# A change to a kernel

A Trainium2 kernel in raw Bass. Each change is traced through the code before it is run; then its result is given, and at the end why.

## The inputs

The reference program's inputs, by name, type and shape:

~~~text
x: float32 [16, 256, 256]
ctx_1024: float32 [16, 120, 256]
g_xattn: float32 [1]
g_ffn: float32 [1]
L0_xattn_pe: float32 [512, 64]
L0_xattn_W_in: float32 [256, 256]
L0_xattn_b_in: float32 [256]
L0_xattn_g_ln: float32 [256]
L0_xattn_beta_ln: float32 [256]
L0_xattn_Wp1: float32 [64, 320]
L0_xattn_bp1: float32 [320]
L0_xattn_Wp2: float32 [320, 256]
L0_xattn_bp2: float32 [256]
L0_xattn_a: float32 [1]
L0_xattn_g1: float32 [256]
L0_xattn_be1: float32 [256]
L0_xattn_W1a: float32 [256, 512]
L0_xattn_b1a: float32 [512]
L0_xattn_W1b: float32 [512, 256]
L0_xattn_b1b: float32 [256]
L0_xattn_g2: float32 [256]
L0_xattn_be2: float32 [256]
L0_xattn_W2a: float32 [256, 512]
L0_xattn_b2a: float32 [512]
L0_xattn_W2b: float32 [512, 256]
L0_xattn_b2b: float32 [256]
L0_ffn_Wm: float32 [256, 256]
L0_ffn_bm: float32 [256]
L0_ffn_expert_emb: float32 [32, 16]
L0_ffn_W1: float32 [16, 32, 128]
L0_ffn_b1: float32 [16, 128]
L0_ffn_W2: float32 [16, 128, 32]
L0_ffn_b2: float32 [16, 32]
L0_ffn_Wo: float32 [256, 256]
L0_ffn_bo: float32 [256]
~~~

## The kernel

This version passes the check below. Parts that the changes do not touch are left out, as marked.

~~~python
import itertools
from contextlib import ExitStack
import numpy as np
import concourse.bass as bass
from concourse import mybir
ALU = mybir.AluOpType
ACT = mybir.ActivationFunctionType
AX = mybir.AxisListType
F32 = mybir.dt.float32
F16 = mybir.dt.float16
NB = 8
NC = 32
CH = 8
L = 316
K2 = 60
SL = CH * 256
TR = 5
SC = 64.0
EPS = 1e-5
BIG = -1e30
NH = 3
N = 256
C_G1, C_BE1, C_B1A, C_G2, C_BE2, C_B2A, C_BM = 0, 2, 4, 8, 10, 12, 16
C_BP1, C_BP2, C_A, C_GX, C_GF, C_B2 = 18, 21, 23, 24, 25, 26
C_N = 42
R_BIN, R_GLN, R_BLN, R_B1B, R_B2B, R_BO = range(6)
THREE = ("hh", "hl", "lh")
UPTO = {2: 5, 3: 9, 4: 13, 5: 17, 6: 21, 7: 25, 8: 32}
WT_AT = {10: 5, 25: 6, 41: 7}
LG_AT = 26
def turn2(b):
    return 8 if b == 0 else 7 + 2 * b
def turn3(b):
    return 10 + 2 * b if b < 7 else 23
def chunks(s):
    return range(UPTO.get(s - 1, 0), UPTO.get(s, 0))
def transposer_uses():
    out = [("conv", NC - 1, 0), ("flip", NC - 1, 0)]
    for s in range(NB):
        out += [("turn", turn2(s), k) for k in range(2)]
        if s >= 4:
            out.append(("wt", s - 4, 0))
        if s >= 2:
            out += [("head", s - 2, g) for g in range(2)]
        if s >= 1:
            out += [("turn", turn3(s - 1), k) for k in range(2)]
    out += [("wt", 4, 0), ("head", 6, 0), ("head", 6, 1), ("turn", 23, 0), ("turn", 23, 1), ("head", 7, 0), ("head", 7, 1)]
    return out
def output_uses():
    out = []
    for n in range(N + 1):
        if n in WT_AT:
            out.append(("wt", WT_AT[n]))
        if n == LG_AT:
            out.append(("lg", 7))
        if n >= 1:
            out.append(("down", n - 1))
        if n >= 32 and n % 32 in (4, 7, 10, 13):
            out.append(("fin", 4 * (n // 32 - 1) + (n % 32 - 4) // 3))
    return out + [("fin", 28 + t) for t in range(4)]
def flamingo_kernel(nc, xd, ctxT, peT, wp1, wp2, win, w1a, w1b, w2a, w2b, wm, wo,
                    ew1, ew2, eb, cols, rows, ident, ramp, tvec, ones, out):
    with ExitStack() as ctx:
        def sb(name, cols_, dt=F32):
            return ctx.enter_context(nc.sbuf_tensor(name, [128, cols_], dt))
        def sem(name):
            return ctx.enter_context(nc.semaphore(name))
        XR = sb("XR", 8192)
        DC = sb("DC", 8192)
        RA = sb("RA", 16384)
        WK = sb("WK", 11264)
        W1 = {h: sb("W1" + h, 2048, F16) for h in "hl"}
        W2 = {h: sb("W2" + h, 2048, F16) for h in "hl"}
        WM = {h: sb("WM" + h, 512, F16) for h in "hl"}
        WO = {h: sb("WO" + h, 512, F16) for h in "hl"}
        EB = {h: sb("EB" + h, 64, F16) for h in "hl"}
        EW1 = sb("EW1", 2048, F16)
        EW2 = sb("EW2", 512)
        CV = sb("CV", C_N)
        BR = sb("BR", 512, F16)
        RB = sb("RB", 256)
        ON = sb("ON", 128, F16)
        ID = sb("ID", 128)
        RMP = sb("RMP", 512)
        SM = sb("SM", 512)
        PT = ctx.enter_context(nc.psum_tensor("PT", [128, 1024], F32))
        PA = ctx.enter_context(nc.psum_tensor("PA", [128, 2048], F32))
        PB = ctx.enter_context(nc.psum_tensor("PB", [128, 1024], F32))
        wpd = nc.dram_tensor("wpd", [2, 2, 256 * L], F16, kind="Internal")
        RZ = W2["l"][:, 0:1536].bitcast(F32)
        RVS = WK[0:33, 10240:10752]
        GX, GF, GXS, GFS = SM[:, 2:3], SM[:, 3:4], SM[:, 4:5], SM[:, 5:6]
        XS = [WK[:, 1024 * i:1024 * i + 1024] for i in range(2)]
        hid = RA[:, 2112:3648]
        wnd = RA[:, 3648:4160]
        whf = RA[:, 4160:6688].rearrange("p (k a n) -> p k a n", k=2, a=2)[:, :, :, 0:L]
        whs = {h: RA[:, 6688 + 632 * i:6688 + 632 * (i + 1)].bitcast(F16).rearrange("p (k a n) -> p k a n", k=2, a=2)
               for i, h in enumerate("hl")}
        ZH = RA[:, 10240:12288].bitcast(F16).rearrange("p (b d) -> p b d", b=16)
        ZL = RA[:, 12288:14336].bitcast(F16).rearrange("p (b d) -> p b d", b=16)
        zf = DC[:, 3840:7936]
        zst, zmv = SM[:, 16:112], SM[:, 112:144]
        zr, nm = SM[:, 144:160], SM[:, 304:320]
        zf3 = zf[0:120].rearrange("p (b n) -> p b n", b=16)
        XN0 = [RA[:, 14336:15360], RA[:, 15360:16384], WK[:, 10240:11264]]
        XN = WK[:, 2048:3072]
        XT = [{h: WK[:, 3072 + 1024 * i + 512 * j:3072 + 1024 * i + 512 * j + 512].bitcast(F16)
               for j, h in enumerate("hl")} for i in range(2)]
        XF = [WK[:, 5120 + 512 * k:5632 + 512 * k] for k in range(2)]
        S = {h: WK[:, 6144 + 1024 * j:6144 + 1024 * j + 1024].bitcast(F16) for j, h in enumerate("hl")}
        SF = [WK[:, 8192 + 512 * i:8192 + 512 * i + 512] for i in range(4)]
        SMX = WK[:, 10240:11264]
        CO = [RMP, EW2]
        WSP = DC
        DC4 = DC[:, :].rearrange("p (b h d) -> p h d b", b=16, h=2)
        CS, CF = PT[:, 0:512], PT[:, 512:1024]
        TS = RA[:, :].bitcast(F16).rearrange("p (h n) -> p h n", h=8)
        SXA = W1["h"][:, :].bitcast(F32)
        SXB = W1["l"][:, :].bitcast(F32)
        RX, RQ, RF = SXA[:, 512:1024], SXB[:, 0:512], SXB[:, 512:1024]
        RD, RG, WH = SXA[:, 0:512], SMX[:, 0:512], SMX[:, 512:1024]
        rm, rs_, rm2, rr, rm0 = (SM[:, 320 + 32 * i:352 + 32 * i] for i in range(5))
        HB = [WK[:, 2048 * i:2048 * i + 2048] for i in range(NH)]
        WB = [WK[:, 6144 + 512 * i:6144 + 512 * i + 512] for i in range(2)] + [
            DC[:, 1024 * i + 512:1024 * i + 1024] for i in (2, 3)]
        PR = [WK[:, 7168:7680], WK[:, 7680:8192], DC[:, 4608:5120]]
        AC = [WK[:, 8192 + 512 * i:8192 + 512 * i + 512] for i in range(2)]
        CM = {h: WK[:, 9216 + 512 * j:9216 + 512 * j + 512].bitcast(F16) for j, h in enumerate("hl")}
        OB = [DC[:, 1024 * i + 512:1024 * i + 1024] for i in range(2)]
        PRE = [PA[:, 0:1024], PA[:, 1024:2048], PT[:, :]]
        pt_list = transposer_uses()
        pt_at = {u: i for i, u in enumerate(pt_list)}
        po_list = output_uses()
        po_at = {u: i for i, u in enumerate(po_list)}
        def pt(kind, i, k):
            if kind == "turn" and i < NB:
                return PA[:, 512 * k:512 * k + 512]
            i = pt_at[kind, i, k] % 2
            return PT[:, 512 * i:512 * i + 512]
        def po(*use):
            i = po_at[use] % 2
            return PB[:, 512 * i:512 * i + 512]
        def row(i):
            return RZ[:, 256 * i:256 * i + 256]
        def col(i):
            return CV[:, i:i + 1]
        def slot(c):
            return RA[:, (c % TR) * SL:(c % TR + 1) * SL].bitcast(F16)
        def heads_of(b):
            return {h: WSP[:, 1024 * b + 512 * j:1024 * b + 512 * j + 512].bitcast(F16) for j, h in enumerate("hl")}
        def iteration(n):
            return n // 32, n // 16 % 2, n % 16
        l_x = [[sem(f"l_x{k}{i}") for i in range(2)] for k in range(2)]
        l_h, l_cv, l_w1a, l_h2, l_id, l_z = (sem("l_" + n) for n in ("h", "cv", "w1a", "h2", "id", "z"))
        l_rv, l_w1, l_w2, l_w3, l_one, l_bo = (sem("l_" + n) for n in ("rv", "w1", "w2", "w3", "one", "bo"))
        s_wp = sem("s_wp")
        l_T = [sem(f"l_T{i}") for i in range(TR)]
        s_ts = [sem(f"s_ts{b}") for b in range(NB)]
        s_out = [sem(f"s_out{u}") for u in range(2)]
        p_hid, p_tap, p_ctx, p_turn, p_l1, p_l2 = (sem("p_" + n) for n in ("hid", "tap", "ctx", "turn", "l1", "l2"))
        p_conv, p_flip, p_head, p_lg, p_wt = (sem("p_" + n) for n in ("conv", "flip", "head", "lg", "wt"))
        p_up, p_down, p_fin = (sem("p_" + n) for n in ("up", "down", "fin"))
        a_tanh, a_w1h, a_hid, a_ea, a_wnd, a_br = (sem("a_" + n) for n in ("tanh", "w1h", "hid", "ea", "wnd", "br"))
        a_zn, a_zh, a_w2h, a_wm, a_wo, a_eb, a_ew = (sem("a_" + n) for n in ("zn", "zh", "w2h", "wm", "wo", "eb", "ew"))
        a_hi, a_turn, a_silu, a_co, a_hh, a_head = (sem("a_" + n) for n in ("hi", "turn", "silu", "co", "hh", "head"))
        a_exp, a_wt, a_gelu = (sem("a_" + n) for n in ("exp", "wt", "gelu"))
        v_gs, v_w1l, v_ea, v_tap, v_whs, v_ctx = (sem("v_" + n) for n in ("gs", "w1l", "ea", "tap", "whs", "ctx"))
        v_zst, v_zag, v_zep, v_znm, v_zn, v_zgb = (sem("v_" + n) for n in ("zst", "zag", "zep", "znm", "zn", "zgb"))
        v_zl, v_dc, v_x0, v_cs = (sem("v_" + n) for n in ("zl", "dc", "x0", "cs"))
        v_rv, v_br, v_w2l, v_wm, v_wo, v_eb, v_ew = (sem("v_" + n) for n in ("rv", "br", "w2l", "wm", "wo", "eb", "ew"))
        v_st, v_ag, v_ep, v_nm = (sem("v_" + n) for n in ("st", "ag", "ep", "nm"))
        v_out, v_gate, v_sum, v_max, v_rd, v_rt = (sem("v_" + n) for n in ("out", "gate", "sum", "max", "rd", "rt"))
        v_sh, v_mul, v_cm, v_fin = (sem("v_" + n) for n in ("sh", "mul", "cm", "fin"))
        g_half, g_zero, g_one, g_zpow, g_pow = (sem("g_" + n) for n in ("half", "zero", "one", "zpow", "pow"))
        g_lo, g_slo, g_gate, g_hlo = (sem("g_" + n) for n in ("lo", "slo", "gate", "hlo"))
        g_bo, g_xo, g_ac, g_cm = (sem("g_" + n) for n in ("bo", "xo", "ac", "cm"))
        def pt_freed(kind, i, k):
            return {"turn": (a_turn, 2 * i + k + 1), "conv": (a_co, i + 1), "flip": (v_dc, i + 1),
                    "head": (a_head, 2 * i + k + 1), "wt": (a_wt, i + 1)}[kind]
        def po_freed(kind, i):
            return {"down": (v_mul, i + 1), "fin": (v_fin, i + 1), "wt": (a_wt, i + 1), "lg": (v_rd, i + 1)}[kind]
        def xt_freed(t):
            if t < 8:
                return p_l1, 4 * t + 4
            for b in range(NB):
                if t == turn2(b):
                    return p_l1, 4 * (8 + b) + 4
                if t == turn3(b):
                    return p_head, 2 * b + 2
        def gated(b):
            return (v_gate, b + 1) if b < 2 else (g_gate, b - 1)
        def summed(n):
            b, g, e = iteration(n)
            return (g_ac, 15 * (n // 16) + e) if e else (v_mul, n + 1)
        def ew_mixed():
            return v_ew, 2
        def sync_program(sp):
            def load_x(key, b):
                sp.dma_start(XS[b % 2].rearrange("p (t n) -> p t n", t=4),
                             xd[512 * b:512 * b + 512, :].rearrange("(t p) n -> p t n", p=128)).then_inc(l_x[key][b % 2], 16)
            def load_T(c):
                if c < TR:
                    sp.wait_ge(s_wp, 64)
                else:
                    sp.wait_ge(p_conv, c - TR + 1)
                for a in range(2):
                    for i in range(2):
                        src = bass.AP(tensor=wpd, offset=(2 * a + i) * 256 * L + c * CH * L, ap=[[1, K2], [L, CH], [1, 256]])
                        sp.dma_start(slot(c)[a * K2:(a + 1) * K2, i * SL:(i + 1) * SL].rearrange("p (d n) -> p d n", n=256),
                                     src).then_inc(l_T[c % TR], 16)
            def by_part(w):
                return w.rearrange("(k p) n -> p k n", p=128)
# ... lines 213 to 218 left out
            sp.dma_start(RA[:, 1600:2112], tvec).then_inc(l_h2, 16)
            sp.dma_start(DC[:, 0:3840], ctxT).then_inc(l_z, 16)
            sp.dma_start(XR[:, 7168:7680], by_part(win)).then_inc(l_z, 16)
            sp.dma_start(RZ[:, :], rows[:, 0:768]).then_inc(l_z, 16)
# ... lines 223 to 227 left out
            for i, h in enumerate("hl"):
                sp.wait_ge(v_whs, i + 1)
                for a in range(2):
                    sp.dma_start(wpd.ap()[a, i, :].rearrange("(k p n) -> p k n", k=2, n=L),
                                 whs[h][:, :, a, :]).then_inc(s_wp, 16)
            sp.wait_ge(v_x0, 1)
# ... lines 234 to 247 left out
                    sp.wait_ge(v_x0, s + 1)
                    load_x(0, s + 2)
                for c in chunks(s):
                    if c + TR < NC:
                        load_T(c + TR)
                if s == NB - 1:
                    for b in range(2):
                        sp.wait_ge(v_x0, 7 + b)
                        load_x(1, b)
            sp.wait_ge(p_conv, NC)
            sp.wait_ge(v_out, NB)
            sp.dma_start(TS[96:98, :, :], ones.rearrange("p (h n) -> p h n", h=8)).then_inc(l_one, 16)
            sp.wait_ge(p_flip, NC)
            sp.dma_start(EW2[:, :], ew2).then_inc(l_w3, 16)
            sp.dma_start(RMP[:, :], ramp).then_inc(l_w3, 16)
            def spread_heads(b):
                ht = heads_of(b)
                sp.wait_ge(a_hh, 2 * b + 2)
                sp.wait_ge(g_hlo, 2 * b + 2)
                for q in range(4):
                    for r in range(3):
                        sp.dma_start(TS[32 * r:32 * r + 32, q:8:4, 512 * b:512 * b + 512],
                                     ht["hhl"[r]][32 * q:32 * q + 32, :].rearrange("p (g n) -> p g n", g=2)).then_inc(s_ts[b], 16)
            for s in range(NB):
                if s >= 1 and s + 1 < NB:
                    sp.wait_ge(v_out, 8 + s)
                    load_x(1, s + 1)
                if s >= 2:
                    spread_heads(s - 2)
            spread_heads(6)
            spread_heads(7)
            for b in range(NB):
                for u in range(2):
                    sp.wait_ge(v_fin, 4 * b + 2 * u + 2)
                    r0 = 512 * b + 256 * u
                    sp.dma_start(out[r0:r0 + 256, :].rearrange("(t p) n -> p t n", p=128),
                                 OB[u].rearrange("p (t n) -> p t n", t=2)).then_inc(s_out[u], 16)
            for u in range(2):
                sp.wait_ge(s_out[u], 16 * NB)
        def tensor_program(pe):
            def take_pt(*use):
                i = pt_at[use]
                if i >= 2:
                    pe.wait_ge(*pt_freed(*pt_list[i - 2]))
                return pt(*use)
            def take_po(*use):
                i = po_at[use]
                if i >= 2:
                    pe.wait_ge(*po_freed(*po_list[i - 2]))
                return po(*use)
            def taps_hidden():
                pe.wait_ge(l_h, 32)
                for n in range(3):
                    m = 128 if n < 2 else 64
                    pe.matmul(PA[0:m, 512 * n:512 * n + 512], RA[0:64, 512 + 128 * n:512 + 128 * n + m], RA[0:64, 0:512],
                              start=True, stop=True).then_inc(p_hid, 1)
            def taps(d):
                pe.wait_ge(a_hid, 3)
                pe.wait_ge(l_h2, 48)
                for k in range(3):
                    m = 128 if k < 2 else 64
                    a = pe.matmul(PB[:, 512 * d:512 * d + 512], RA[0:m, 832 + 256 * k + 128 * d:832 + 256 * k + 128 * d + 128],
                                  hid[0:m, 512 * k:512 * k + 512], start=(k == 0), stop=(k == 2))
                a.then_inc(p_tap, 1)
            def context(p):
                q0 = 2 * (p % 2)
                pe.wait_ge(l_z, 48)
                if p < 2:
                    pe.wait_ge(a_hid, 3)
                else:
                    pe.wait_ge(v_ctx, p - 1)
                for b in range(4):
                    bb = 4 * p + b
                    for k in range(2):
                        a = pe.matmul(PA[0:120, 512 * q0 + 256 * b:512 * q0 + 256 * b + 256],
                                      DC[:, 1920 * k + 120 * bb:1920 * k + 120 * bb + 120],
                                      XR[:, 7168 + 256 * k:7168 + 256 * k + 256], start=(k == 0), stop=(k == 1))
                a.then_inc(p_ctx, 1)
            def turn(t, src):
                for k in range(2):
                    if t >= NB:
                        bank = take_pt("turn", t, k)
                    else:
                        bank = pt("turn", t, k)
                        if t:
                            pe.wait_ge(a_silu, 4 * (t - 1) + k + 1)
                    for i in range(4):
                        a = pe.transpose(bank[:, 128 * i:128 * i + 128], src[:, 256 * i + 128 * k:256 * i + 128 * k + 128], ID[:, :])
                    a.then_inc(p_turn, 1)
            def layer1(j, t, w):
                pe.wait_ge(a_hi, 2 * t + 2)
                pe.wait_ge(g_lo, 2 * t + 2)
                xt = XT[t % 2]
                for n in range(4):
                    pa = PA[:, 512 * n:512 * n + 512]
                    if j and (n > 1 or j >= NB):
                        pe.wait_ge(a_silu, 4 * (j - 1) + n + 1)
                    for i, (k, (a, b)) in enumerate((k, ab) for k in range(2) for ab in THREE):
                        m = pe.matmul(pa, w[a][:, 512 * k + 128 * n:512 * k + 128 * n + 128], xt[b][:, 512 * k:512 * k + 512],
                                      start=(i == 0), stop=(i == 5))
                    m.then_inc(p_l1, 1)
            def layer2(j, w):
                pe.wait_ge(g_slo, 4 * j + 4)
                for t in range(4):
                    o = PB[:, 256 * t:256 * t + 256]
                    pe.matmul(o, ON[0:33, :], BR[0:33, 256 * (j // NB):256 * (j // NB) + 256], start=True, stop=False)
                    for i, (k, (a, b)) in enumerate((k, ab) for k in range(4) for ab in THREE):
                        m = pe.matmul(o, S[b][:, 512 * k + 128 * t:512 * k + 128 * t + 128],
                                      w[a][:, 1024 + 256 * k:1024 + 256 * k + 256],
                                      start=False, stop=(i == 11))
                m.then_inc(p_l2, 1)
            def conv(c):
                s = slot(c)
# ... lines 361 to 372 left out
            def flip(c):
                if c:
                    pe.wait_ge(v_dc, c)
                pe.wait_ge(a_co, c + 1)
                for h in range(2):
                    for i in range(2):
                        m = pe.transpose(CF[:, 256 * h + 128 * i:256 * h + 128 * i + 128],
                                         CO[c % 2][:, 256 * i + 128 * h:256 * i + 128 * h + 128], ID[:, :])
                m.then_inc(p_flip, 1)
            def convs(s):
                for c in chunks(s):
                    conv(c)
                    if c:
                        flip(c - 1)
            def heads(b):
                t = turn3(b)
                xt = XT[t % 2]
                pe.wait_ge(a_hi, 2 * t + 2)
                pe.wait_ge(g_lo, 2 * t + 2)
                for g in range(2):
                    bank = take_pt("head", b, g)
                    for i, (k, (a, bb)) in enumerate((k, ab) for k in range(2) for ab in THREE):
                        m = pe.matmul(bank, WM[a][:, 256 * k + 128 * g:256 * k + 128 * g + 128], xt[bb][:, 512 * k:512 * k + 512],
                                      start=(i == 0), stop=(i == 5))
                    m.then_inc(p_head, 1)
            def logits(b, p):
                ht = heads_of(b)
                pe.wait_ge(a_hh, 2 * b + 2)
                pe.wait_ge(g_hlo, 2 * b + 2)
                for t in range(4):
                    for g in range(2):
                        for j, (a, bb) in enumerate(THREE):
                            m = pe.matmul(p[:, 128 * t:128 * t + 128].rearrange("p (q g e) -> p q g e", q=4, g=2)[:, :, g, :],
                                          ht[bb][:, 512 * g + 128 * t:512 * g + 128 * t + 128], EB[a][:, :],
                                          start=(j == 0), stop=(j == 2))
                m.then_inc(p_lg, 1)
            def weights_turned(b, bank):
                pe.wait_ge(v_rt, 14 * b + 14)
                for t in range(4):
                    m = pe.transpose(bank[:, 128 * t:128 * t + 128], WH[:, 128 * t:128 * t + 128], ID[:, :])
                m.then_inc(p_wt, 1)
# ... lines 414 to 424 left out
            for s in range(1, NB + 1):
# ... lines 426 to 428 left out
                if s == 1:
# ... lines 430 to 432 left out
                    pe.wait_ge(g_one, 1)
                else:
                    pe.wait_ge(v_out, s - 1)
                layer2(s - 1, W1)
# ... lines 437 to 440 left out
            for s in range(NB):
# ... lines 442 to 462 left out
                if s >= 1:
                    pe.wait_ge(v_nm, turn3(s - 1) + 1)
                    turn(turn3(s - 1), WSP[:, 1024 * (s - 1):1024 * s])
            def up(k):
                n, p = divmod(k, 2)
                b, g, e = iteration(n)
                if k >= 3:
                    pe.wait_ge(a_gelu, k - 2)
                elif k == 2:
                    pe.wait_ge(a_head, 16)
                if p == 0 and g == 0 and e == 0:
                    pe.wait_ge(s_ts[b], 192)
                if k == 0:
# ... lines 476 to 485 left out
                m.then_inc(p_up, 1)
            def down(n):
                b, g, e = iteration(n)
                hb = HB[n % NH]
                o = take_po("down", n)
                if n >= N - 2:
                    pe.wait_ge(a_gelu, 2 * n + 2)
                for q in range(4):
                    m = pe.matmul(o[32 * q:32 * q + 32, :], EW2[:, 32 * e:32 * e + 32], hb[:, 512 * q:512 * q + 512],
                                  start=True, stop=True)
                m.then_inc(p_down, 1)
            def finish(b, t):
                pf = take_po("fin", 4 * b + t)[:, 0:256]
                pe.wait_ge(g_cm, 2 * b + 2)
                for i, (g, (a, bb)) in enumerate((g, ab) for g in range(2) for ab in THREE):
                    m = pe.matmul(pf, CM[bb][:, 512 * g + 128 * t:512 * g + 128 * t + 128], WO[a][:, 256 * g:256 * g + 256],
                                  start=(i == 0), stop=(i == 5))
                m.then_inc(p_fin, 1)
# ... lines 504 to 510 left out
            pe.wait_ge(v_nm, turn3(7) + 1)
            turn(23, WSP[:, 7168:8192])
            pe.wait_ge(v_out, 16)
            logits(6, PB[:, 0:512])
# ... lines 515 to 517 left out
            for n in range(N + 1):
                if n in WT_AT:
                    weights_turned(WT_AT[n], take_po("wt", WT_AT[n]))
                if n == LG_AT:
                    logits(7, take_po("lg", 7))
                if n + 1 < N:
                    up(2 * n + 2)
                if n >= 1:
                    down(n - 1)
                if n + 1 < N:
                    up(2 * n + 3)
                if n >= 32 and n % 32 in (4, 7, 10, 13):
                    finish(n // 32 - 1, (n % 32 - 4) // 3)
            for t in range(4):
                finish(NB - 1, t)
        def vector_program(ve):
            def split_lo(w, hi, lo, done):
                ve.scalar_tensor_tensor(out=lo, in0=w, scalar=SC, in1=hi, op0=ALU.mult, op1=ALU.subtract).then_inc(done, 1)
            def place(i):
                o = 160 + 48 * (i % 3)
                return SM[:, o:o + 24], SM[:, o + 24:o + 32], SM[:, o + 32:o + 36]
            def norm_stats(i, src):
                sm, mv, rs = place(i)
                for t in range(4):
                    a = ve.bn_stats(sm[:, 6 * t:6 * t + 6], src[:, 256 * t:256 * t + 256])
                a.then_inc(v_st, 1)
            def norm_aggr(i):
                sm, mv, rs = place(i)
                ve.wait_ge(v_st, i + 1)
                for t in range(4):
                    a = ve.bn_aggr(mv[:, 2 * t:2 * t + 2], sm[:, 6 * t:6 * t + 6])
                a.then_inc(v_ag, 1)
            def norm_eps(i):
                sm, mv, rs = place(i)
                ve.wait_ge(v_ag, i + 1)
                ve.tensor_scalar(rs, mv[:, 1:8:2], EPS, None, ALU.add).then_inc(v_ep, 1)
            def apply(src, dst, mv, rs, done):
                for t in range(4):
                    a = ve.tensor_scalar(dst[:, 256 * t:256 * t + 256], src[:, 256 * t:256 * t + 256],
                                         mv[:, 2 * t:2 * t + 1], rs[:, t:t + 1], ALU.subtract, ALU.mult)
                a.then_inc(done, 1)
            def norm_apply(i, src, dst):
                sm, mv, rs = place(i)
                ve.wait_ge(g_pow, i + 1)
                apply(src, dst, mv, rs, v_nm)
            def first_norm(b):
                o = 160 + 48 * (b % 3)
                mv, rs = SM[:, o + 24:o + 32], SM[:, o + 32:o + 40]
                ve.wait_ge(l_x[0][b % 2], 16 * (b // 2 + 1))
                norm_stats(b, XS[b % 2])
                norm_aggr(b)
                ve.wait_ge(v_ag, b + 1)
                ve.tensor_scalar(rs[:, 0:4], mv[:, 1:8:2], EPS, None, ALU.add)
                ve.tensor_scalar(rs[:, 4:8], mv[:, 1:8:2], 1.0 + EPS, EPS * EPS, ALU.mult, ALU.add).then_inc(v_ep, 1)
            def normed_twice(b):
                o = 160 + 48 * (b % 3)
                ve.wait_ge(g_pow, b + 1)
                if b:
                    ve.wait_ge(p_turn, 2 * b)
                apply(XS[b % 2], XN, SM[:, o + 24:o + 32], SM[:, o + 36:o + 40], v_nm)
            def normed_once(b):
                o = 160 + 48 * (b % 3)
                if b == 2:
                    ve.wait_ge(v_br, 1)
                apply(XS[b % 2], XN0[b % 3], SM[:, o + 24:o + 32], SM[:, o + 32:o + 36], v_x0)
            def gated_norm(b, step):
                i, src = turn2(b), XR[:, 1024 * b:1024 * b + 1024]
                if step == 0:
                    ve.wait_ge(*gated(b))
                    norm_stats(i, src)
                elif step == 1:
                    norm_aggr(i)
                elif step == 2:
                    norm_eps(i)
                else:
                    ve.wait_ge(p_turn, 2 * turn2(b - 1) + 2 if b else 16)
                    norm_apply(i, src, XN)
            def third_norm(b, step):
                i, src = turn3(b), XR[:, 1024 * b:1024 * b + 1024]
                if step == 0:
                    ve.wait_ge(v_out, 9 + b)
                    norm_stats(i, src)
                elif step == 1:
                    norm_aggr(i)
                elif step == 2:
                    norm_eps(i)
                else:
                    norm_apply(i, src, WSP[:, 1024 * b:1024 * b + 1024])
            def taps(d):
                ve.wait_ge(p_tap, d + 1)
                if d == 0:
                    ve.wait_ge(a_wnd, 1)
                    ve.wait_ge(g_zero, 1)
                for a in range(2):
                    m = ve.scalar_tensor_tensor(
                        out=whf[:, d, a, 59 + a:315 + a], in0=PB[:, 512 * d + a:512 * d + 512:2],
                        scalar=CV[:, C_BP2 + d:C_BP2 + d + 1], in1=wnd[:, a:512:2], op0=ALU.add, op1=ALU.mult)
                m.then_inc(v_tap, 1)
# ... lines 616 to 627 left out
            def context_affine(u):
                c0, c1 = 64 * u, 64 * u + 64
                for n, (i, o) in enumerate(((R_GLN, ALU.mult), (R_BLN, ALU.add))):
                    if n:
                        ve.wait_ge(v_zgb, 2 * u + 1)
                    ve.tensor_tensor(zf3[:, :, c0:c1], zf3[:, :, c0:c1],
                                     row(i)[0:120, c0:c1].unsqueeze(1).broadcast_to([120, 16, 64]), o).then_inc(v_zgb, 1)
            def context_lo(u):
                c0, c1 = 64 * u, 64 * u + 64
                ve.wait_ge(a_zh, u + 1)
                ve.tensor_tensor(ZL[0:120, :, c0:c1], zf3[:, :, c0:c1], ZH[0:120, :, c0:c1], ALU.subtract).then_inc(v_zl, 1)
            def conv_out(c):
                ve.wait_ge(p_flip, c + 1)
                if c == 0:
                    ve.wait_ge(v_zl, 4)
                ve.tensor_scalar(DC4[:, :, CH * c:CH * c + CH, :],
                                 CF.rearrange("p (h d b) -> p h d b", h=2, b=32)[:, :, :, 0:16],
                                 1.0 / SC, None, ALU.mult).then_inc(v_dc, 1)
            def convs_out(s):
                for c in chunks(s):
                    if c:
                        conv_out(c - 1)
            def first_out(b):
                ve.wait_ge(p_l2, b + 1)
                if b == 0:
                    ve.wait_ge(v_x0, b + 1)
# ... lines 654 to 665 left out
            def gate(b):
                xr = XR[:, 1024 * b:1024 * b + 1024]
                ve.wait_ge(v_out, b + 1)
                ve.wait_ge(v_dc, NC)
                ve.tensor_tensor(xr, xr, DC[:, 1024 * b:1024 * b + 1024], ALU.mult).then_inc(v_gate, 1)
            def second_sum(b):
                xs = XS[b % 2]
                ve.wait_ge(l_x[1][b % 2], 16 * (b // 2 + 1))
                ve.scalar_tensor_tensor(out=xs, in0=XR[:, 1024 * b:1024 * b + 1024], scalar=GX, in1=xs,
                                        op0=ALU.mult, op1=ALU.add).then_inc(v_sum, 1)
            def second_out(b):
                ve.wait_ge(p_l2, 9 + b)
                ve.wait_ge(v_sum, b + 1)
                ve.scalar_tensor_tensor(out=XR[:, 1024 * b:1024 * b + 1024], in0=PB[:, :], scalar=GXS, in1=XS[b % 2],
                                        op0=ALU.mult, op1=ALU.add).then_inc(v_out, 1)
            def g16(ap):
                return ap.rearrange("p (a e) -> p a e", e=16)
            def b16(ap):
                return ap.unsqueeze(2).broadcast_to([128, 32, 16])
            def less_max(b, p):
                ve.wait_ge(p_lg, b + 1)
                ve.tensor_reduce(rm0, g16(p), AX.X, ALU.max).then_inc(v_max, 1)
                ve.wait_ge(v_max, b + 1)
                if b:
                    ve.wait_ge(a_exp, b)
                    ve.wait_ge(v_rt, 14 * (b - 1) + 4)
                ve.tensor_tensor(g16(RD), g16(p), b16(rm0), ALU.subtract).then_inc(v_rd, 1)
            def route(b, i):
                v = 14 * b
                if i == 0:
                    ve.wait_ge(v_rd, b + 1)
                    if b:
                        ve.wait_ge(v_rt, v)
                    else:
                        ve.wait_ge(l_w3, 32)
                    m = ve.scalar_tensor_tensor(out=RQ, in0=RD, scalar=0.0, in1=RMP[:, :], op0=ALU.is_equal, op1=ALU.mult)
                elif i == 1:
                    ve.wait_ge(v_rt, v + 1)
                    m = ve.tensor_reduce(rm2, g16(RQ), AX.X, ALU.max)
                elif i == 2:
                    ve.wait_ge(v_rt, v + 2)
                    m = ve.tensor_tensor(g16(RF), g16(RQ), b16(rm2), ALU.is_equal)
                elif i == 3:
                    ve.wait_ge(v_rt, v + 3)
                    m = ve.scalar_tensor_tensor(out=RQ, in0=RF, scalar=BIG, in1=RD, op0=ALU.mult, op1=ALU.add)
                elif i == 4:
                    ve.wait_ge(v_rt, v + 4)
                    m = ve.tensor_reduce(rm, g16(RQ), AX.X, ALU.max)
                elif i == 5:
                    ve.wait_ge(a_exp, b + 1)
                    m = ve.tensor_reduce(rs_, g16(RX), AX.X, ALU.add)
                elif i == 6:
                    ve.wait_ge(v_rt, v + 5)
                    m = ve.tensor_tensor(g16(RQ), g16(RQ), b16(rm), ALU.is_equal)
                elif i == 7:
                    ve.wait_ge(v_rt, v + 6)
                    m = ve.reciprocal(rr, rs_)
                elif i == 8:
                    ve.wait_ge(v_rt, v + 7)
                    m = ve.tensor_tensor(RQ, RQ, RMP[:, :], ALU.mult)
                elif i == 9:
                    ve.wait_ge(v_rt, v + 8)
                    m = ve.tensor_tensor(g16(RX), g16(RX), b16(rr), ALU.mult)
                elif i == 10:
                    ve.wait_ge(v_rt, v + 9)
                    m = ve.tensor_reduce(rm2, g16(RQ), AX.X, ALU.max)
                elif i == 11:
                    ve.wait_ge(v_rt, v + 11)
                    m = ve.tensor_tensor(g16(RG), g16(RQ), b16(rm2), ALU.is_equal)
                elif i == 12:
                    ve.wait_ge(v_rt, v + 12)
                    m = ve.tensor_tensor(RF, RF, RG, ALU.add)
                else:
                    ve.wait_ge(v_rt, v + 13)
                    if b:
                        ve.wait_ge(p_wt, b)
                    m = ve.tensor_tensor(WH, RX, RF, ALU.mult)
                m.then_inc(v_rt, 1)
# ... lines 744 to 829 left out
            for s in range(NB):
                if s >= 3:
                    for i in range(4):
                        route(s - 3, i)
                if s >= 1:
                    second_out(s - 1)
                r = iter(range(4, 14) if s >= 3 else ())
                third = iter(range(4) if s else ())
                gn = iter(range(4) if s + 1 < NB else ())
                for ch in "rlrlnlrnrnlrn" + "e" + "r" * 10:
                    if ch == "r":
                        for i in itertools.islice(r, 1):
                            route(s - 3, i)
                    elif ch == "l":
                        for i in itertools.islice(third, 1):
                            third_norm(s - 1, i)
                    elif ch == "n":
                        for i in itertools.islice(gn, 1):
                            gated_norm(s + 1, i)
                    elif s >= 2:
                        less_max(s - 2, PB[:, 0:512])
                second_sum(s)
            second_out(7)
            for i in range(3):
                third_norm(7, i)
            route(5, 0)
            route(5, 1)
            third_norm(7, 3)
            route(5, 2)
            route(5, 3)
            less_max(6, PB[:, 0:512])
            def spread(n):
                b, g, e = iteration(n)
                if n % 32 == 0:
                    ve.wait_ge(a_wt, b + 1)
                if n == 0:
                    ve.wait_ge(g_hlo, 16)
                    ve.wait_ge(g_lo, 48)
                    ve.wait_ge(p_l2, 16)
                    ve.wait_ge(p_lg, 7)
                ve.stream_shuffle(WB[n % 4], WSP[:, 1024 * b:1024 * b + 512], [16 * g + e] * 32).then_inc(v_sh, 1)
            def down(n):
                b, g, e = iteration(n)
                dst = PR[n % 3] if e else AC[g]
                ve.wait_ge(p_down, n + 1)
                ve.wait_ge(v_sh, n + 1)
                if e == 0 and b:
                    ve.wait_ge(g_cm, 2 * (b - 1) + g + 1)
                elif e and n > 3:
                    m = n - 3 if (n - 3) % 16 else n - 4
                    ve.wait_ge(*summed(m))
                ve.scalar_tensor_tensor(out=dst, in0=po("down", n), scalar=col(C_B2 + e), in1=WB[n % 4],
                                        op0=ALU.add, op1=ALU.mult).then_inc(v_mul, 1)
                if e == 15:
                    ve.wait_ge(*summed(n))
                    if g == 0 and b:
                        ve.wait_ge(p_fin, 4 * b)
                    ve.tensor_copy(CM["h"][:, 512 * g:512 * g + 512], AC[g]).then_inc(v_cm, 1)
            def finish(b, t):
                u = t // 2
                ve.wait_ge(p_fin, 4 * b + t + 1)
                ve.wait_ge(g_xo, 4 * b + t + 1)
                if t % 2 == 0 and b:
                    ve.wait_ge(s_out[u], 16 * b)
                ve.scalar_tensor_tensor(
                    out=OB[u][:, 256 * (t % 2):256 * (t % 2) + 256], in0=po("fin", 4 * b + t)[:, 0:256], scalar=GFS,
                    in1=XR[:, 1024 * b + 256 * t:1024 * b + 256 * t + 256], op0=ALU.mult, op1=ALU.add).then_inc(v_fin, 1)
            spread(0)
            for n in range(N + 1):
                if n < 10:
                    route(5, n + 4)
                elif 11 <= n < 25:
                    route(6, n - 11)
                elif n == LG_AT:
                    less_max(7, po("lg", 7))
                elif 27 <= n < 41:
                    route(7, n - 27)
                if n >= 1:
                    down(n - 1)
                if n + 1 < N:
                    spread(n + 1)
                if n >= 32 and n % 32 in (4, 7, 10, 13):
                    finish(n // 32 - 1, (n % 32 - 4) // 3)
            for t in range(4):
                finish(NB - 1, t)
        def scalar_program(ac):
            def split_hi(w, hi, done):
                ac.activation(hi, w, ACT.Copy, scale=SC).then_inc(done, 1)
            def turn(t, gcol, bcol):
                for k in range(2):
                    bank = pt("turn", t, k)
                    aff = dict(func=ACT.Copy) if gcol is None else dict(func=ACT.Identity, scale=col(gcol + k), bias=col(bcol + k))
                    ac.wait_ge(p_turn, 2 * t + k + 1)
                    if k == 0 and t >= 2:
                        ac.wait_ge(*xt_freed(t - 2))
                    ac.activation(XT[t % 2]["h"][:, 512 * k:512 * k + 512], bank, **aff).then_inc(a_hi, 1)
                    if t:
                        ac.wait_ge(g_lo, 2 * t + k - 1)
                    ac.activation(XF[k], bank, **aff).then_inc(a_turn, 1)
            def layer1(j, bcol):
                for n in range(4):
                    pa = PA[:, 512 * n:512 * n + 512]
                    ac.wait_ge(p_l1, 4 * j + n + 1)
                    if j and n == 0:
                        ac.wait_ge(p_l2, j)
                    ac.activation(S["h"][:, 512 * n:512 * n + 512], pa, ACT.Silu, scale=1.0 / SC, bias=col(bcol + n))
                    if j:
                        ac.wait_ge(g_slo, 4 * j + n - 3)
                    if j >= 10 and n >= 2:
                        ac.wait_ge(g_hlo, 2 * (j - 10) + n - 1)
                    ac.activation(SF[n], pa, ACT.Silu, scale=1.0 / SC, bias=col(bcol + n)).then_inc(a_silu, 1)
            def conv_sums(c):
                ac.wait_ge(p_conv, c + 1)
                if c >= 2:
                    ac.wait_ge(p_flip, c - 1)
                ac.activation(CO[c % 2][:, :], CS, ACT.Copy).then_inc(a_co, 1)
            def heads(b):
                ht = heads_of(b)
                for g in range(2):
                    bank = pt("head", b, g)
                    ac.wait_ge(p_head, 2 * b + g + 1)
                    ac.activation(ht["h"][:, 512 * g:512 * g + 512], bank, ACT.Identity, scale=1.0 / SC,
                                  bias=col(C_BM + g)).then_inc(a_hh, 1)
                    if b < 7:
                        ac.wait_ge(g_slo, 4 * min(9 + b, 15) + 3 + g)
                    else:
                        ac.wait_ge(g_hlo, 13 + g)
                    ac.activation(SF[2 + g], bank, ACT.Identity, scale=1.0 / SC, bias=col(C_BM + g)).then_inc(a_head, 1)
            def exp(b):
                ac.wait_ge(v_rd, b + 1)
                if b:
                    ac.wait_ge(v_rt, 14 * b)
                ac.activation(RX, RD, ACT.Exp, scale=1.0 / SC).then_inc(a_exp, 1)
            def weights(b, bank):
                ac.wait_ge(p_wt, b + 1)
                ac.wait_ge(s_ts[b], 192)
                ac.activation(WSP[:, 1024 * b:1024 * b + 512], bank, ACT.Copy).then_inc(a_wt, 1)
            ac.wait_ge(l_cv, 16)
            ac.activation(SM[:, 2:4], CV[:, C_GX:C_GX + 2], ACT.Tanh).then_inc(a_tanh, 1)
            for n in range(3):
                m = 128 if n < 2 else 64
                ac.wait_ge(p_hid, n + 1)
                ac.activation(hid[0:m, 512 * n:512 * n + 512], PA[0:m, 512 * n:512 * n + 512], ACT.Silu,
                              bias=CV[0:m, C_BP1 + n:C_BP1 + n + 1]).then_inc(a_hid, 1)
            ac.activation(SM[:, 0:1], col(C_A), ACT.Exp).then_inc(a_ea, 1)
            ac.wait_ge(v_ea, 1)
            ac.wait_ge(l_h2, 48)
# ... lines 977 to 991 left out
            def context_hi(u):
                ac.wait_ge(v_zgb, 2 * u + 2)
                ac.activation(ZH[0:120, :, 64 * u:64 * u + 64], zf3[:, :, 64 * u:64 * u + 64], ACT.Copy).then_inc(a_zh, 1)
# ... lines 995 to 1033 left out
            def gelu(k):
                n, p = divmod(k, 2)
                ac.wait_ge(p_up, k + 1)
                if k == 0:
                    ac.wait_ge(v_out, 16)
                elif k == 2:
                    ac.wait_ge(g_lo, 48)
                    ac.wait_ge(p_head, 16)
                ac.activation(HB[n % NH][:, 1024 * p:1024 * p + 1024], PRE[k % 3], ACT.Gelu, scale=1.0 / SC).then_inc(a_gelu, 1)
# ... lines 1043 to 1049 left out
            for n in range(N + 1):
                if n in WT_AT:
                    weights(WT_AT[n], po("wt", WT_AT[n]))
                if n == 11:
                    exp(6)
# ... lines 1055 to 1059 left out
        def pool_program(po_):
            def power(i):
                o, n = 160 + 48 * (i % 3) + 32, 8 if i < NB else 4
                po_.wait_ge(v_ep, i + 1)
                po_.tensor_tensor(SM[:, o:o + n], SM[:, o:o + n], SM[:, 6:7].broadcast_to([128, n]), ALU.pow).then_inc(g_pow, 1)
            def turn_lo(t):
                for k in range(2):
                    hi, lo = (XT[t % 2][h][:, 512 * k:512 * k + 512] for h in "hl")
                    po_.wait_ge(a_turn, 2 * t + k + 1)
                    po_.tensor_tensor(lo, XF[k], hi, ALU.subtract).then_inc(g_lo, 1)
            def layer1_lo(j):
                for n in range(4):
                    sh, sl = (S[h][:, 512 * n:512 * n + 512] for h in "hl")
                    po_.wait_ge(a_silu, 4 * j + n + 1)
                    po_.tensor_tensor(sl, SF[n], sh, ALU.subtract).then_inc(g_slo, 1)
            def add_row(x):
                x = x.rearrange("p (t n) -> p t n", n=256)
                return po_.tensor_tensor(x, x, RB[:, :].unsqueeze(1).broadcast_to(list(x.shape)), ALU.add)
            def heads_lo(b):
                ht = heads_of(b)
                for g in range(2):
                    po_.wait_ge(a_head, 2 * b + g + 1)
                    po_.tensor_tensor(ht["l"][:, 512 * g:512 * g + 512], SF[2 + g], ht["h"][:, 512 * g:512 * g + 512],
                                      ALU.subtract).then_inc(g_hlo, 1)
            def gate(b):
                xr = XR[:, 1024 * b:1024 * b + 1024]
                po_.wait_ge(v_out, b + 1)
                po_.wait_ge(v_dc, NC)
                po_.tensor_tensor(xr, xr, DC[:, 1024 * b:1024 * b + 1024], ALU.mult).then_inc(g_gate, 1)
            po_.memset(SM[:, 6:7], -0.5).then_inc(g_half, 1)
            po_.memset(whf, 0.0).then_inc(g_zero, 1)
# ... lines 1091 to 1125 left out
            for n in range(N + 1):
                if n == 2:
                    po_.wait_ge(l_bo, 16)
                    po_.wait_ge(a_tanh, 1)
                    po_.tensor_scalar(RB[:, :], RB[:, :], GF, None, ALU.mult).then_inc(g_bo, 1)
                if n < N and n % 32 in (14, 18, 22, 26):
                    b, t = n // 32, (n % 32 - 14) // 4
                    if n == 14:
# ... lines 1134 to 1136 left out
                if n >= 1:
                    m = n - 1
                    b, g, e = iteration(m)
                    if e:
                        po_.wait_ge(v_mul, m + 1)
                        if e > 1:
                            po_.wait_ge(*summed(m - 1))
                        po_.tensor_tensor(AC[g], AC[g], PR[m % 3], ALU.add).then_inc(g_ac, 1)
                    if e == 15:
                        hi, lo = (CM[h][:, 512 * g:512 * g + 512] for h in "hl")
                        po_.wait_ge(v_cm, 2 * b + g + 1)
                        po_.tensor_tensor(lo, AC[g], hi, ALU.subtract).then_inc(g_cm, 1)
        block = ctx.enter_context(nc.Block())
        @block.tensor
        def _(eng):
            tensor_program(eng)
        @block.vector
        def _(eng):
            vector_program(eng)
        @block.scalar
        def _(eng):
            scalar_program(eng)
        @block.gpsimd
        def _(eng):
            pool_program(eng)
        @block.sync
        def _(eng):
            sync_program(eng)
def kernel(**inputs):
# ... lines 1166 to 1169 left out
    X, F = "L0_xattn_", "L0_ffn_"
# ... lines 1171 to 1173 left out
    def byp(v):
        return v.reshape(-1, 128).T
# ... lines 1176 to 1178 left out
    cols = np.concatenate([
        byp(a[X + "g1"]), byp(a[X + "be1"]), byp(a[X + "b1a"]), byp(a[X + "g2"]), byp(a[X + "be2"]),
        byp(a[X + "b2a"]), byp(a[F + "bm"]), byp(bp1), byp(a[X + "bp2"]), one(a[X + "a"]),
        one(a["g_xattn"]), one(a["g_ffn"]), np.tile(a[F + "b2"].T, (4, 1))], axis=1)
# ... lines 1183 to 1188 left out
    ew1 = np.concatenate([np.tile(a[F + "W1"].transpose(1, 0, 2).reshape(32, 2048), (3, 1)),
                          np.tile(a[F + "b1"].reshape(1, 2048), (2, 1))])
    ew2 = a[F + "W2"].transpose(1, 0, 2).reshape(128, 512)
    ramp = np.broadcast_to(np.tile(np.arange(16, 0, -1, dtype=f32), 32)[None, :], (128, 512))
# ... lines 1193 to 1202 left out
    for name, v in ins:
        v = np.ascontiguousarray(v)
        arrays[f"in_{name}"] = v
        args.append(nc.dram_tensor(f"in_{name}", v.shape, _mybir.dt.from_np(v.dtype), kind="ExternalInput").ap())
    args.append(nc.dram_tensor("out_0", (4096, 256), _mybir.dt.float32, kind="ExternalOutput").ap())
# ... lines 1208 to 1211 left out
~~~

## The check

Each version is built for the chip and then run in the instruction-level simulator with its race detector on. The run must end, and the outputs must be finite and agree with the reference within bounds. A version can fail by a data race, a semaphore race, a deadlock, NaN or inf, wrong values, a read of memory that it has not written, or a refusal by the build. The simulator fills memory that was never written with NaN and refuses most reads of bytes that still belong to an earlier tile.

## Change 1, to the kernel above

~~~diff
--- before.py
+++ after.py
@@ -87,6 +87,7 @@
         PA = ctx.enter_context(nc.psum_tensor("PA", [128, 2048], F32))
         PB = ctx.enter_context(nc.psum_tensor("PB", [128, 1024], F32))
         wpd = nc.dram_tensor("wpd", [2, 2, 256 * L], F16, kind="Internal")
+        wtd = nc.dram_tensor("wtd", [NB, 128, 512], F32, kind="Internal")
         RZ = W2["l"][:, 0:1536].bitcast(F32)
         RVS = WK[0:33, 10240:10752]
         GX, GF, GXS, GFS = SM[:, 2:3], SM[:, 3:4], SM[:, 4:5], SM[:, 5:6]
@@ -157,6 +158,8 @@
         l_T = [sem(f"l_T{i}") for i in range(TR)]
         s_ts = [sem(f"s_ts{b}") for b in range(NB)]
         s_out = [sem(f"s_out{u}") for u in range(2)]
+        s_wt = sem("s_wt")
+        l_wb = [sem(f"l_wb{i}") for i in range(4)]
         p_hid, p_tap, p_ctx, p_turn, p_l1, p_l2 = (sem("p_" + n) for n in ("hid", "tap", "ctx", "turn", "l1", "l2"))
         p_conv, p_flip, p_head, p_lg, p_wt = (sem("p_" + n) for n in ("conv", "flip", "head", "lg", "wt"))
         p_up, p_down, p_fin = (sem("p_" + n) for n in ("up", "down", "fin"))
@@ -170,7 +173,7 @@
         v_rv, v_br, v_w2l, v_wm, v_wo, v_eb, v_ew = (sem("v_" + n) for n in ("rv", "br", "w2l", "wm", "wo", "eb", "ew"))
         v_st, v_ag, v_ep, v_nm = (sem("v_" + n) for n in ("st", "ag", "ep", "nm"))
         v_out, v_gate, v_sum, v_max, v_rd, v_rt = (sem("v_" + n) for n in ("out", "gate", "sum", "max", "rd", "rt"))
-        v_sh, v_mul, v_cm, v_fin = (sem("v_" + n) for n in ("sh", "mul", "cm", "fin"))
+        v_mul, v_cm, v_fin = (sem("v_" + n) for n in ("mul", "cm", "fin"))
         g_half, g_zero, g_one, g_zpow, g_pow = (sem("g_" + n) for n in ("half", "zero", "one", "zpow", "pow"))
         g_lo, g_slo, g_gate, g_hlo = (sem("g_" + n) for n in ("lo", "slo", "gate", "hlo"))
         g_bo, g_xo, g_ac, g_cm = (sem("g_" + n) for n in ("bo", "xo", "ac", "cm"))
@@ -275,13 +278,42 @@
                 if s >= 2:
                     spread_heads(s - 2)
             spread_heads(6)
+            def keep_weights(b):
+                sp.wait_ge(a_wt, b + 1)
+                sp.dma_start(wtd.ap()[b, :, :], WSP[:, 1024 * b:1024 * b + 512]).then_inc(s_wt, 16)
+            def spread_weights(n):
+                b, g, e = iteration(n)
+                if n % 32 == 0:
+                    sp.wait_ge(s_wt, 16 * (b + 1))
+                if n >= 4:
+                    sp.wait_ge(v_mul, n - 3)
+                src = bass.AP(tensor=wtd, offset=(128 * b + 16 * g + e) * 512, ap=[[32 * 512, 4], [0, 32], [1, 512]])
+                sp.dma_start(WB[n % 4].rearrange("(q r) n -> q r n", q=4), src).then_inc(l_wb[n % 4], 16)
+            def store(b, u):
+                sp.wait_ge(v_fin, 4 * b + 2 * u + 2)
+                r0 = 512 * b + 256 * u
+                sp.dma_start(out[r0:r0 + 256, :].rearrange("(t p) n -> p t n", p=128),
+                             OB[u].rearrange("p (t n) -> p t n", t=2)).then_inc(s_out[u], 16)
+            for b in range(4):
+                keep_weights(b)
+            sp.wait_ge(p_l2, 16)
+            sp.wait_ge(g_hlo, 14)
+            spread_weights(0)
+            spread_weights(1)
             spread_heads(7)
-            for b in range(NB):
-                for u in range(2):
-                    sp.wait_ge(v_fin, 4 * b + 2 * u + 2)
-                    r0 = 512 * b + 256 * u
-                    sp.dma_start(out[r0:r0 + 256, :].rearrange("(t p) n -> p t n", p=128),
-                                 OB[u].rearrange("p (t n) -> p t n", t=2)).then_inc(s_out[u], 16)
+            keep_weights(4)
+            sp.wait_ge(p_lg, 7)
+            spread_weights(2)
+            spread_weights(3)
+            for n in range(N):
+                if n + 4 < N:
+                    spread_weights(n + 4)
+                if n in (10, 25, 41):
+                    keep_weights(WT_AT[n])
+                if n >= 32 and n % 32 in (8, 14):
+                    store(n // 32 - 1, n % 32 // 14)
+            for u in range(2):
+                store(NB - 1, u)
             for u in range(2):
                 sp.wait_ge(s_out[u], 16 * NB)
         def tensor_program(pe):
@@ -858,21 +890,14 @@
             route(5, 2)
             route(5, 3)
             less_max(6, PB[:, 0:512])
-            def spread(n):
-                b, g, e = iteration(n)
-                if n % 32 == 0:
-                    ve.wait_ge(a_wt, b + 1)
-                if n == 0:
-                    ve.wait_ge(g_hlo, 16)
-                    ve.wait_ge(g_lo, 48)
-                    ve.wait_ge(p_l2, 16)
-                    ve.wait_ge(p_lg, 7)
-                ve.stream_shuffle(WB[n % 4], WSP[:, 1024 * b:1024 * b + 512], [16 * g + e] * 32).then_inc(v_sh, 1)
             def down(n):
                 b, g, e = iteration(n)
                 dst = PR[n % 3] if e else AC[g]
                 ve.wait_ge(p_down, n + 1)
-                ve.wait_ge(v_sh, n + 1)
+                ve.wait_ge(l_wb[n % 4], 16 * (n // 4 + 1))
+                if n == 0:
+                    ve.wait_ge(g_hlo, 16)
+                    ve.wait_ge(g_lo, 48)
                 if e == 0 and b:
                     ve.wait_ge(g_cm, 2 * (b - 1) + g + 1)
                 elif e and n > 3:
@@ -894,7 +919,6 @@
                 ve.scalar_tensor_tensor(
                     out=OB[u][:, 256 * (t % 2):256 * (t % 2) + 256], in0=po("fin", 4 * b + t)[:, 0:256], scalar=GFS,
                     in1=XR[:, 1024 * b + 256 * t:1024 * b + 256 * t + 256], op0=ALU.mult, op1=ALU.add).then_inc(v_fin, 1)
-            spread(0)
             for n in range(N + 1):
                 if n < 10:
                     route(5, n + 4)
@@ -906,8 +930,6 @@
                     route(7, n - 27)
                 if n >= 1:
                     down(n - 1)
-                if n + 1 < N:
-                    spread(n + 1)
                 if n >= 32 and n % 32 in (4, 7, 10, 13):
                     finish(n // 32 - 1, (n % 32 - 4) // 3)
             for t in range(4):
~~~

### Trace

1. The diff, hunk by hunk.
   - A DRAM tensor `wtd` of [8, 128, 512] F32 is added.
   - Semaphores `s_wt` (one) and `l_wb[0..3]` are added; `v_sh` is removed.
   - The SP program gains `keep_weights` (SBUF `WSP` to `wtd`, `s_wt` +16), `spread_weights` (`wtd` to `WB[n % 4]`, `l_wb[n % 4]` +16) and `store` (the old output loop as a function). They are interleaved with `spread_heads(7)`.
   - On the vector engine `spread` and its `stream_shuffle` go, with the waits `a_wt`, `g_hlo` 16, `g_lo` 48, `p_l2` 16 and `p_lg` 7. `down` now waits on `l_wb[n % 4]`, and on `g_hlo` and `g_lo` at n = 0.

2. Source indices. `offset=(128 * b + 16 * g + e) * 512` with `[[32 * 512, 4], [0, 32], [1, 512]]` reads row 32q + 16g + e for quadrant q and repeats it 32 times. For n = 0 these are rows 0, 32, 64 and 96. For n = 255 (b = 7, g = 1, e = 15) they are rows 31, 63, 95 and 127 of block 7. This equals the old shuffle index `16 * g + e` in each quadrant. A source may repeat, so the values are as intended.

3. Destination form. `WB[n % 4].rearrange("(q r) n -> q r n", q=4)` makes dim 0 step 32 partitions and dim 1 step one partition. The Trainium skill's DMA page warns that an SBUF-side pattern whose non-leading dim steps whole partitions builds and runs but mis-addresses on the chip. The page describes no refusal of this untransposed form, so it is a hardware fault. Whether the simulator follows the flat reading is not settled by the printed code. It stays a second fault.

4. `l_wb` reuse. Can two loads be outstanding on one slot? `spread_weights(n)` for n >= 4 waits `v_mul >= n - 3`. For n = 4 that is `v_mul` 1, set by `down(0)`, which had waited `l_wb[0] >= 16`. For n = 100, `v_mul` 97 means `down(96)` ran after `l_wb[0] >= 16 * 25`. For n = 255, `v_mul` 252 means `down(251)`, which waited `l_wb[3] >= 16 * 63`. So each slot has one load in flight, and its WAR is closed by the same wait.

5. Is the first use of the `WB` slots safe? `WB[0]` and `WB[1]` are `WK` 6144 to 7168, the bytes of `S["h"]`. `sp.wait_ge(p_l2, 16)` covers `layer2(15)`, which itself waited `g_slo` 64. `WB[2]` is `DC` 2560 to 3072 and `WB[3]` is 3584 to 4096, the low halves of heads 2 and 3. Their DMA readers are covered through `a_wt` 4, because `weights` waits `s_ts[b]` 192, and their matmul readers are covered by `p_lg` 7. This closes.

6. Waits removed from the vector engine. `PR[0]` and `PR[1]` overlap `S["l"]`; `second_out(7)` still waits `p_l2` 16 earlier on that queue. `PR[2]`, `DC` 4608 to 5120, overlaps head 4's low half; `less_max(6, ...)` still waits `p_lg` 7. `AC[0]` overlaps `SF[0]`, and the `g_hlo`/`g_lo` waits moved into `down(0)`. These hold.

7. Could SP's in-order queue deadlock? `keep_weights(0..3)` need `a_wt` 4, from weights turned in steps 4 to 7, and `spread_heads(7)` does not feed them. In the loop, n = 10 issues `spread_weights(14)`, which waits `v_mul` 11, and then `keep_weights(5)` waits `a_wt` 6. The scalar loop produces that at n = 10. `store(0, 0)` at n = 40 waits `v_fin` 2, given by `finish` at n = 36 and 39. `store(0, 1)` at n = 46 waits `v_fin` 4, given by n = 45. No cycle appears. Some scalar and pool set-up lines are left out.

8. `s_wt` counts. `for b in range(4): keep_weights(b)` issues four DMAs on the one semaphore. Each waits only `a_wt, b + 1` before issue; none waits for the previous DMA. Then `spread_weights(0)` executes `sp.wait_ge(s_wt, 16 * (b + 1))`, that is `s_wt >= 16`, while up to 64 counts are outstanding. Does anything order the first DMA's completion ahead of the others' increments? The waits `p_l2` 16 and `g_hlo` 14 concern compute only.

9. The Trainium skill's DMA page says each of the up to 16 SDMA engines posts its own +1, that completion is not FIFO per issuing engine, and that two in-flight DMAs sharing a semaphore can fill each other's count. Each [128, 512] transfer uses 16 engines. Eight engines finishing blocks 0 and 1 early give 16 while half of block 0 has not landed. So the wait of 16 can be met by different increments, and `wtd[0]` can be read before it is written.

10. Later trips repeat it. `spread_weights(32)`, issued at n = 28, waits 32 after six keeps (0 to 5 by n = 25) have been issued, 96 counts in all. At n = 60 the wait is 48 with all eight keeps issued (0 to 7 by n = 41). No full-total wait precedes these. The kernel's other shared DMA semaphores with printed waits take a full total (`s_wp` 64, `s_ts[b]` 192 = 12 × 16) or keep one slot in flight, so this case differs from them.

11. Weighing. The intermediate wait on `s_wt` is fixed by program structure on every schedule, and it is the first new DMA wait reached. A DRAM race on `wtd` is its consequence. The partition-split destination of step 3 comes later, with the first load itself. The forecast is a semaphore race at `s_wt`.

Verdict before the run: it fails with a semaphore race (chance of passing: 8 in 100).

### Result

The version was refused by the build.

~~~text
AssertionError: Cannot rearrange SBTensorHandle or PSumTensorHandle across different partitions
  line 1184, in flamingo_kernel: @block.sync
  line 1186, in _: sync_program(eng)
  line 301, in sync_program: spread_weights(0)
  line 291, in spread_weights: sp.dma_start(WB[n % 4].rearrange("(q r) n -> q r n", q=4), src).then_inc(l_wb[n % 4], 16)
~~~

## Trying a fix

The build refuses the destination in `spread_weights`: `WB[n % 4].rearrange("(q r) n -> q r n", q=4)` splits the 128 partitions of an SBUF tensor into two dims. Step 3 marked this line but took it to build; it stops at the first call, `spread_weights(0)`. A repair must address partitions through dim 0 alone. Four DMAs, one per 32-partition quadrant, do so, each repeating row 128b + 32q + 16g + e. One load then adds 4 × 16 = 64 to `l_wb[n % 4]`, so `down` must wait for 64 per use. The fault of steps 8 to 10 stands behind it: `s_wt >= 16` can be met by another block's increments. One semaphore per block, counting a single DMA, mends that.

~~~diff
--- before.py
+++ after.py
@@ -159,5 +159,5 @@
         s_ts = [sem(f"s_ts{b}") for b in range(NB)]
         s_out = [sem(f"s_out{u}") for u in range(2)]
-        s_wt = sem("s_wt")
+        s_wt = [sem(f"s_wt{b}") for b in range(NB)]
         l_wb = [sem(f"l_wb{i}") for i in range(4)]
         p_hid, p_tap, p_ctx, p_turn, p_l1, p_l2 = (sem("p_" + n) for n in ("hid", "tap", "ctx", "turn", "l1", "l2"))
@@ -281,13 +281,14 @@
             def keep_weights(b):
                 sp.wait_ge(a_wt, b + 1)
-                sp.dma_start(wtd.ap()[b, :, :], WSP[:, 1024 * b:1024 * b + 512]).then_inc(s_wt, 16)
+                sp.dma_start(wtd.ap()[b, :, :], WSP[:, 1024 * b:1024 * b + 512]).then_inc(s_wt[b], 16)
             def spread_weights(n):
                 b, g, e = iteration(n)
                 if n % 32 == 0:
-                    sp.wait_ge(s_wt, 16 * (b + 1))
+                    sp.wait_ge(s_wt[b], 16)
                 if n >= 4:
                     sp.wait_ge(v_mul, n - 3)
-                src = bass.AP(tensor=wtd, offset=(128 * b + 16 * g + e) * 512, ap=[[32 * 512, 4], [0, 32], [1, 512]])
-                sp.dma_start(WB[n % 4].rearrange("(q r) n -> q r n", q=4), src).then_inc(l_wb[n % 4], 16)
+                for q in range(4):
+                    src = bass.AP(tensor=wtd, offset=(128 * b + 32 * q + 16 * g + e) * 512, ap=[[0, 32], [1, 512]])
+                    sp.dma_start(WB[n % 4][32 * q:32 * q + 32, :], src).then_inc(l_wb[n % 4], 16)
             def store(b, u):
                 sp.wait_ge(v_fin, 4 * b + 2 * u + 2)
@@ -895,5 +896,5 @@
                 dst = PR[n % 3] if e else AC[g]
                 ve.wait_ge(p_down, n + 1)
-                ve.wait_ge(l_wb[n % 4], 16 * (n // 4 + 1))
+                ve.wait_ge(l_wb[n % 4], 64 * (n // 4 + 1))
                 if n == 0:
                     ve.wait_ge(g_hlo, 16)
~~~

Each destination is now a plain 32-partition slice, the form that `spread_heads` already uses, so the refusal should go. `down` waits for all 64 counts of its load, and `v_mul` keeps one load per slot in flight. Each `s_wt[b]` counts one DMA. New risks are counts up to 4096 on `l_wb`, the zero-step source, and a race on the reused `DC` or `WK` bytes that the refusal hid. The traced waits appear to cover those bytes, so a pass is likelier. Chance of passing: 77 in 100.

The patched version passed the check.

The run confirms the patch as a whole: the build accepts the quadrant slices, and the outputs agree in the simulator; the patched version was not run on a chip. It cures the refusal and keeps the trip through `wtd`. What it gives up is the single DMA per load: each load is now four. No run tested the `s_wt[b]` hunk alone, so the race it removes rests on the code.

## Why change 1 failed

The rule is the builder's own, stated in its assertion: a rearrange of an `SBTensorHandle` or `PSumTensorHandle` must leave the partition axis whole. Before the change the printed lines kept to it. SBUF views such as `XS[b % 2].rearrange("p (t n) -> p t n", t=4)` split only the free axis, and rearranges such as `"(t p) n -> p t n"` act on DRAM.

On a chip. The build refuses this version, so no program exists and nothing reaches a chip.

The trace in hindsight. Step 3 quoted the exact line and its partition split, then went wrong at "The page describes no refusal of this untransposed form, so it is a hardware fault". A page about the chip and neuron-cc was taken to settle what the builder's `rearrange` accepts. The printed code hinted otherwise: `spread_heads` reaches partition groups by slicing, with separate DMAs. Step 11 also ranked by run order, although operands are checked while the program is built.

The `s_wt` suspicion of steps 8 to 10 follows from the code and the DMA page: 64 counts can be outstanding at a wait for 16. No run reached it, and the patched version removes it with `s_wt[b]`. Step 10 miscounts at n = 28: under SP program order n = 25 has already issued `keep_weights(6)` (`WT_AT[25]` is 6), so keeps 0 to 6 are issued by then, seven keeps and 112 counts, not six and 96. The wait of 32 is still short of the total. The wait arithmetic of step 4 holds.

To carry over. When a new operand rearranges an SBUF or PSUM tensor of raw Bass (an `SBTensorHandle` or `PSumTensorHandle`), check first that the pattern leaves the partition axis whole, because this builder asserts on a split there. Slicing, with one DMA for each partition group, is one way to reach the groups; the semaphore total must then be recounted.
